# Pre-scaled adjacency masks with column fusion on the vector engine, two-tile total trees, and a re-derived exponent chain on the tensor engine

A Trainium2 kernel in raw Bass, reviewed for correctness before it was run.

## The reference

~~~python
import numpy as np
import jax
import jax.numpy as jnp
def _softmax(x, axis=-1):
    return jax.nn.softmax(x, axis=axis)
def _gelu(x):
    return jax.nn.gelu(x, approximate=True)
def _silu(x):
    return jax.nn.silu(x)
def _sigmoid(x):
    return jax.nn.sigmoid(x)
def _layernorm(x, axis=-1, eps=1e-05):
    m = jnp.mean(x, axis=axis, keepdims=True)
    v = jnp.var(x, axis=axis, keepdims=True)
    return (x - m) / jnp.sqrt(v + eps)
def _scatter_add(tgt, idx, src, axis=0):
    return tgt.at[idx].add(src)
def _segment_sum(src, seg, n):
    return jax.ops.segment_sum(src, seg, n)
kernel_name = 'mk_adj_preln_d1_adj_r2_474416'
def setup_inputs(seed: int=0):
    np.random.seed(seed)
    _w = jnp.asarray
    def _rec_inputs():
        import jax
        import jax.numpy as jnp
        _gk = jax.random.key(seed)
        x = -9.806e-05 + 1 * jax.random.normal(jax.random.fold_in(_gk, 1), (4096, 64), jnp.float32)
        _a = jax.random.bernoulli(jax.random.fold_in(_gk, 2), 0.00390625, (4096, 4096))
        _af = _a.astype(jnp.float32)
        adj = _af
        return (x, adj)
    x, adj = _rec_inputs()
    def _L0_gnn_setup():
        import jax, jax.numpy as jnp
        import numpy as np
        N, D_IN, D_OUT = (4096, 64, 64)
        MAX_NEIGH = 100
        DECAY = 0.5
        key = jax.random.key(seed)
        k1, k2, k3, k4 = jax.random.split(key, 4)
        stdv = 1.0 / np.sqrt(D_OUT)
        inputs = {'input': jax.random.normal(k1, (N, D_IN), dtype=jnp.float32), 'adj': jax.random.randint(k2, (N, N), 0, 2).astype(jnp.float32), 'weight': jax.random.uniform(k3, (D_IN, D_OUT), minval=-stdv, maxval=stdv, dtype=jnp.float32), 'bias': jax.random.uniform(k4, (D_OUT,), minval=-stdv, maxval=stdv, dtype=jnp.float32)}
        return inputs
    _L0_gnn_all = _L0_gnn_setup()
    _L0_gnn_in = {k: v for k, v in _L0_gnn_all.items() if k in ('weight', 'bias')}
    del _L0_gnn_all
    return {'x': x, 'adj': adj, 'L0_gnn_weight': _L0_gnn_in['weight'], 'L0_gnn_bias': _L0_gnn_in['bias']}
def reference(x, adj, L0_gnn_weight, L0_gnn_bias):
    import jax
    import jax.numpy as jnp
    def _L0_gnn_ref(input, adj, weight, bias):
        import jax, jax.numpy as jnp
        import numpy as np
        N, D_IN, D_OUT = (4096, 64, 64)
        MAX_NEIGH = 100
        DECAY = 0.5
        support = input @ weight
        mask = (adj != 0).astype(support.dtype)
        rank = jnp.cumsum(mask, axis=1)
        deg = rank[:, -1:]
        k = jnp.minimum(deg, float(MAX_NEIGH))
        pos = rank - (deg - k)
        w = mask * jnp.where(pos > 0, DECAY ** (k - pos), 0.0)
        out = w @ support + bias
        return out
    h = jnp.maximum(_layernorm(x, axis=-1), 0.0)
    x = x + _L0_gnn_ref(h, adj, L0_gnn_weight, L0_gnn_bias)
    return x
_drawn_inputs = setup_inputs
def setup_inputs(seed=0):
    import zlib
    import numpy as np
    out = dict(_drawn_inputs(seed))
    spreads = {}
    factors = {}
    for name, (base, spread) in spreads.items():
        noise = np.random.default_rng([zlib.crc32(name.encode()), seed]).standard_normal(out[name].shape)
        drawn = base * np.exp(spread * noise) if base else spread * noise
        out[name] = jnp.asarray(drawn.astype(out[name].dtype))
    for name, factor in factors.items():
        out[name] = (out[name] * factor).astype(out[name].dtype)
    return out
~~~

## The kernel before

This version passed the check below.

~~~python
import concourse.bass as bass
from concourse import mybir
from contextlib import ExitStack
def gnn_decay_kernel(nc, x, adj, weight, bias, out):
    fp32 = mybir.dt.float32
    bf16 = mybir.dt.bfloat16
    i16 = mybir.dt.int16
    ALU = mybir.AluOpType
    ACT = mybir.ActivationFunctionType
    AX = mybir.AxisListType
    N, D = x.shape
    P = 128
    T = N // P
    NT = N // P
    GT = 4
    NG = NT // GT
    NC = GT
    LAG = T // 2
    AHEAD = 5
    TURN = 8
    MAX_NEIGH = 100
    STEP = 128.0
    OWN = MAX_NEIGH * STEP
    SCALE = 2.0 ** (127 - MAX_NEIGH)
    EPS = 1e-5
    LEVELS = T.bit_length() - 1
    RND = 4
    RT = T // RND
    ROUNDS = range(RND - 1, -1, -1)
    adj_t = adj.rearrange("(n q) j -> n q j", q=P)
    out_p = out.rearrange("(m k q) d -> m q k d", q=P, k=2)
    ctx = ExitStack()
    with ctx:
        def sb(name, shape, dt):
            return ctx.enter_context(nc.sbuf_tensor(name, shape, dt))
        def pb(name, shape, dt):
            return ctx.enter_context(nc.psum_tensor(name, shape, dt))
        def sem(name):
            return ctx.enter_context(nc.semaphore(name))
        adj_f = sb("adj_f", [P, GT, N], fp32)
        masks = sb("masks", [P, 2, GT, N], bf16)
        part_sums = [sb(f"part_sums{l}", [P, P, T >> (l + 1)], bf16) for l in range(LEVELS - 1)]
        totals = sb("totals", [P, 2, GT, P], bf16)
        totals_t = sb("totals_t", [P, 2, GT, P], bf16)
        w_t = sb("w_t", [P, NC, 2, P], bf16)
        support = sb("support", [P, T, 3, D], bf16)
        x_rows = sb("x_rows", [P, NT, D], fp32)
        xb = x_rows
        bias_b = sb("bias_b", [P, D], fp32)
        sum_a = sb("sum_a", [P, 2, D], fp32)
        sum_b = sb("sum_b", [P, 2, D], fp32)
        x_cols = sb("x_cols", [P, T, D], fp32)
        cen = sb("cen", [P, T, D], fp32)
        h = x_cols
        h_t = sb("h_t", [P, T // 2, P], fp32)
        rest = sb("rest", [P, T, D], fp32)
        sq = rest
        row_sum = sb("row_sum", [P, T], fp32)
        mean = sb("mean", [P, T], fp32)
        sq_sum = sb("sq_sum", [P, T], fp32)
        var_eps = sb("var_eps", [P, T], fp32)
        std, rough, newton_a, newton_b = (sb(n, [P, T], fp32) for n in ("std", "rough", "newton_a", "newton_b"))
        rstd = sb("rstd", [P, T], fp32)
        w2 = sb("w2", [P, P], fp32)
        ident_f = sb("ident_f", [P, P], fp32)
        ident = sb("ident", [P, P], bf16)
        diag_own = sb("diag_own", [P, P], bf16)
        diag_past = sb("diag_past", [P, P], bf16)
        behind = sb("behind", [P, P], bf16)
        chain = [pb(f"chain{c}", [P, 512], fp32) for c in range(NC)]
        acc = pb("acc", [P, 2, 2, 512], fp32)
        x_loaded = sem("x_loaded")
        rows_loaded = sem("rows_loaded")
        weight_loaded = sem("weight_loaded")
        adj_loaded = [sem(f"adj_loaded{k}") for k in range(GT)]
        zeroed = sem("zeroed")
        w2_zeroed = sem("w2_zeroed")
        consts_ready = sem("consts_ready")
        ln_step = sem("ln_step")
        sum_ready = sem("sum_ready")
        mean_ready = sem("mean_ready")
        cen_ready = sem("cen_ready")
        sq_ready = sem("sq_ready")
        std_ready = sem("std_ready")
        h_ready = sem("h_ready")
        h_turned = sem("h_turned")
        h_t_ready = sem("h_t_ready")
        support_ps_ready = sem("support_ps_ready")
        high_ready = sem("high_ready")
        rest_ready = sem("rest_ready")
        low_ready = sem("low_ready")
        middle_ready = sem("middle_ready")
        mask_ready = sem("mask_ready")
        halved = sem("halved")
        totals_ready = sem("totals_ready")
        totals_turned = sem("totals_turned")
        totals_t_ready = sem("totals_t_ready")
        chain_ready = [sem(f"chain_ready{c}") for c in range(NC)]
        w_ready = [sem(f"w_ready{c}") for c in range(NC)]
        w_used = [sem(f"w_used{c}") for c in range(NC)]
        low_added = sem("low_added")
        middle_added = sem("middle_added")
        rows_done = sem("rows_done")
        stored = sem("stored")
        block = ctx.enter_context(nc.Block())
        @block.sync
        def _(sp):
            sp.dma_start(x_cols[:, :, :], x.rearrange("(p t) d -> p t d", t=T)).then_inc(x_loaded, 16)
            for k in range(GT):
                sp.dma_start(adj_f[:, k, :], adj_t[k]).then_inc(adj_loaded[k], 16)
            with sp.Fori(1, NG) as g:
                for k in range(GT):
                    sp.wait_ge(mask_ready, GT * g + (k + 1 - GT))
                    sp.dma_start(adj_f[:, k, :], adj_t[GT * g + k]).then_inc(adj_loaded[k], 16)
            with sp.Fori(0, 2 * NG) as q:
                sp.wait_ge(rows_done, q + 2)
                sp.dma_start(out_p[q], xb[:, bass.ds(2 * q, 2), :]).then_inc(stored, 16)
            sp.wait_ge(stored, 16 * 2 * NG)
        @block.gpsimd
        def _(pool):
            nc.gpsimd.memset(w2[:, :], 0.0).then_inc(w2_zeroed, 1)
            nc.gpsimd.memset(ident_f[:, :], 0.0).then_inc(zeroed, 1)
            nc.gpsimd.memset(ident[:, :], 0.0).then_inc(zeroed, 1)
            nc.gpsimd.memset(diag_own[:, :], 0.0).then_inc(zeroed, 1)
            nc.gpsimd.memset(diag_past[:, :], 0.0).then_inc(zeroed, 1)
            nc.gpsimd.memset(behind[:, :], -STEP).then_inc(zeroed, 1)
            pool.wait_ge(zeroed, 5)
            for m, value in ((ident_f, 1.0), (ident, 1.0), (diag_own, OWN), (diag_past, -(OWN + STEP))):
                nc.gpsimd.affine_select(out=m[:, :], in_=m[:, :], compare_op=ALU.not_equal, fill=value, base=0,
                                        pattern=[[-1, P]], channel_multiplier=1).then_inc(consts_ready, 1)
            nc.gpsimd.affine_select(out=behind[:, :], in_=behind[:, :], compare_op=ALU.is_gt, fill=0.0, base=0,
                                    pattern=[[-1, P]], channel_multiplier=1).then_inc(consts_ready, 1)
            pool.wait_ge(mean_ready, 1)
            nc.gpsimd.tensor_tensor(cen[:, :, :], x_cols[:, :, :], mean[:, :].unsqueeze(2).to_broadcast([P, T, D]),
                                    ALU.subtract).then_inc(cen_ready, 1)
            pool.wait_ge(ln_step, 7)
            pool.wait_ge(cen_ready, 1)
            for r in ROUNDS:
                ts = slice(r * RT, (r + 1) * RT)
                nc.gpsimd.tensor_tensor(h[:, ts, :], cen[:, ts, :],
                                        rstd[:, ts].unsqueeze(2).to_broadcast([P, RT, D]),
                                        ALU.mult).then_inc(h_ready, 1)
            for n, r in enumerate(ROUNDS):
                ts = slice(r * RT, (r + 1) * RT)
                pool.wait_ge(middle_ready, n + 1)
                nc.gpsimd.tensor_tensor(support[:, ts, 2, :], rest[:, ts, :], support[:, ts, 1, :],
                                        ALU.subtract).then_inc(low_ready, 1)
            pool.wait_ge(rows_loaded, 32)
            nc.gpsimd.tensor_tensor(xb[:, :, :], x_rows[:, :, :],
                                    bias_b[:, :].unsqueeze(1).to_broadcast([P, NT, D]),
                                    ALU.add).then_inc(rows_done, 1)
        @block.scalar
        def _(act):
            act.wait_ge(w2_zeroed, 1)
            act.dma_start(w2[0:D, 0:D], weight).then_inc(weight_loaded, 16)
            act.dma_start(w2[D:2 * D, D:2 * D], weight).then_inc(weight_loaded, 16)
            act.dma_start(bias_b[:, :], bias.rearrange("(a d) -> a d", a=1).to_broadcast([P, D]))\
               .then_inc(rows_loaded, 16)
            act.wait_ge(cen_ready, 1)
            nc.scalar.activation(sq[:, :, :], cen[:, :, :], ACT.Square).then_inc(sq_ready, 1)
            act.wait_ge(ln_step, 2)
            nc.scalar.activation(std[:, :], var_eps[:, :], ACT.Sqrt).then_inc(std_ready, 1)
            def turn_h(n):
                r = ROUNDS[n]
                act.wait_ge(h_turned, n + 1)
                nc.scalar.activation(h_t[:, 4 * r:4 * r + 4, :],
                                     acc[:, 1, n % 2, :].rearrange("p (a b) -> p a b", a=4),
                                     ACT.Relu).then_inc(h_t_ready, 1)
            def high_part(n):
                r = ROUNDS[n]
                act.wait_ge(support_ps_ready, n + 1)
                nc.scalar.activation(support[:, r * RT:(r + 1) * RT, 0, :],
                                     chain[2 + n % 2][:, :].rearrange("p (t d) -> p t d", d=D),
                                     ACT.Copy, scale=SCALE).then_inc(high_ready, 1)
            def middle_part(n):
                ts = slice(ROUNDS[n] * RT, (ROUNDS[n] + 1) * RT)
                act.wait_ge(rest_ready, n + 1)
                nc.scalar.activation(support[:, ts, 1, :], rest[:, ts, :], ACT.Copy).then_inc(middle_ready, 1)
            for n in range(RND + 2):
                if n < RND:
                    turn_h(n)
                if 1 <= n <= RND:
                    high_part(n - 1)
                if n >= 2:
                    middle_part(n - 2)
                if n == RND - 1:
                    act.dma_start(x_rows[:, :, :], x.rearrange("(n q) d -> q n d", q=P)).then_inc(rows_loaded, 16)
            def weigh(c, n, slot, reuse):
                act.wait_ge(chain_ready[c], n + 1)
                if reuse:
                    act.wait_ge(w_used[c], n - 1)
                nc.scalar.activation(w_t[:, c, slot, :].bitcast(i16), chain[c][:, :P],
                                     ACT.Relu).then_inc(w_ready[c], 1)
            STEPS = NG * T
            START = LAG + TURN
            for n in range(START):
                for c in range(NC):
                    m = n - LAG * (c // 2)
                    if m >= 0:
                        weigh(c, m, m % 2, m >= 2)
            with act.Fori(0, (STEPS - START) // TURN) as u:
                for n in range(TURN):
                    for c in range(NC):
                        weigh(c, TURN * u + (START + n - LAG * (c // 2)), n % 2, True)
            for n in range(STEPS, STEPS + LAG):
                for c in (2, 3):
                    weigh(c, n - LAG, n % 2, True)
        @block.vector
        def _(dve):
            dve.wait_ge(x_loaded, 16)
            nc.vector.reduce_sum(row_sum[:, :], x_cols[:, :, :], AX.X).then_inc(sum_ready, 1)
            dve.wait_ge(sum_ready, 1)
            nc.vector.tensor_scalar(mean[:, :], row_sum[:, :], 1.0 / D, None, ALU.mult).then_inc(mean_ready, 1)
            def mask(v, i, h2):
                b, k, g = i // 2 % 2, i % 2 * 2 + h2, i // 2
                dve.wait_ge(adj_loaded[k], 32 * v + 16 * (g + 1))
                if g >= 2:
                    dve.wait_ge(chain_ready[k], 2 * T * v + T * (g - 1))
                nc.vector.tensor_scalar(masks[:, b, k, :], adj_f[:, k, :], 0.0, None,
                                        ALU.not_equal).then_inc(mask_ready, 1)
            def total(v, i, h2):
                b, k, n = i // 2 % 2, i % 2 * 2 + h2, 2 * i + h2
                dve.wait_ge(mask_ready, 8 * v + (n + 1))
                src = masks[:, b, k, :].rearrange("q (p t) -> q p t", t=T)
                for l in range(LEVELS):
                    half = T >> (l + 1)
                    if l:
                        dve.wait_ge(halved, 8 * (LEVELS - 1) * v + ((LEVELS - 1) * n + l))
                    if half > 1:
                        nc.vector.tensor_tensor(part_sums[l][:, :, :], src[:, :, 0:half], src[:, :, half:2 * half],
                                                ALU.add).then_inc(halved, 1)
                        src = part_sums[l]
                    else:
                        nc.vector.tensor_tensor(totals[:, b, k, :], src[:, :, 0], src[:, :, 1],
                                                ALU.add).then_inc(totals_ready, 1)
            def turn_out(v, i):
                b, p = i // 2 % 2, i % 2
                dve.wait_ge(totals_turned, 4 * v + (i + 1))
                nc.vector.tensor_copy(totals_t[:, b, 2 * p:2 * p + 2, :],
                                      acc[:, b, p, 6 * D:6 * D + P].bitcast(bf16).rearrange("p (k i) -> p k i", k=2))\
                    .then_inc(totals_t_ready, 1)
            def combine(v, i):
                b, p = i // 2 % 2, i % 2
                for c in (2 * p, 2 * p + 1):
                    dve.wait_ge(w_used[c], 2 * T * v + T * (i // 2 + 1))
                part = acc[:, b, p, 0:6 * D].rearrange("q (k s d) -> q k s d", k=2, s=3)
                rows = xb[:, bass.ds(8 * v + 2 * i, 2), :]
                nc.vector.tensor_tensor(sum_a[:, :, :], part[:, :, 2, :], rows, ALU.add).then_inc(low_added, 1)
                dve.wait_ge(low_added, 4 * v + (i + 1))
                nc.vector.tensor_tensor(sum_b[:, :, :], part[:, :, 1, :], sum_a[:, :, :],
                                        ALU.add).then_inc(middle_added, 1)
                dve.wait_ge(middle_added, 4 * v + (i + 1))
                nc.vector.tensor_tensor(rows, part[:, :, 0, :], sum_b[:, :, :], ALU.add).then_inc(rows_done, 1)
            def rest_part(n):
                ts = slice(ROUNDS[n] * RT, (ROUNDS[n] + 1) * RT)
                dve.wait_ge(high_ready, n + 1)
                nc.vector.scalar_tensor_tensor(
                    out=rest[:, ts, :], in0=chain[2 + n % 2][:, :].rearrange("p (t d) -> p t d", d=D), scalar=SCALE,
                    in1=support[:, ts, 0, :], op0=ALU.mult, op1=ALU.subtract).then_inc(rest_ready, 1)
            def rstd_rows():
                dve.wait_ge(sq_ready, 1)
                nc.vector.reduce_sum(sq_sum[:, :], sq[:, :, :], AX.X).then_inc(ln_step, 1)
                dve.wait_ge(ln_step, 1)
                nc.vector.tensor_scalar(var_eps[:, :], sq_sum[:, :], 1.0 / D, EPS, ALU.mult, ALU.add)\
                    .then_inc(ln_step, 1)
                dve.wait_ge(std_ready, 1)
                nc.vector.reciprocal(rough[:, :], std[:, :]).then_inc(ln_step, 1)
                dve.wait_ge(ln_step, 3)
                nc.vector.tensor_tensor(newton_a[:, :], rough[:, :], rough[:, :], ALU.mult).then_inc(ln_step, 1)
                dve.wait_ge(ln_step, 4)
                nc.vector.tensor_tensor(newton_b[:, :], newton_a[:, :], var_eps[:, :], ALU.mult).then_inc(ln_step, 1)
                dve.wait_ge(ln_step, 5)
                nc.vector.tensor_scalar(newton_a[:, :], newton_b[:, :], -0.5, 1.5, ALU.mult, ALU.add)\
                    .then_inc(ln_step, 1)
                dve.wait_ge(ln_step, 6)
                nc.vector.tensor_tensor(rstd[:, :], newton_a[:, :], rough[:, :], ALU.mult).then_inc(ln_step, 1)
            mask(0, 0, 0)
            rstd_rows()
            total(0, 0, 0)
            mask(0, 0, 1)
            total(0, 0, 1)
            rest_part(0)
            rest_part(1)
            turn_out(0, 0)
            rest_part(2)
            rest_part(3)
            def pair(v, i):
                mask(v, i, 0)
                total(v, i, 0)
                if i >= 4:
                    combine(v, i - 4)
                mask(v, i, 1)
                total(v, i, 1)
                turn_out(v, i)
            for i in (1, 2, 3):
                pair(0, i)
            dve.wait_ge(rows_done, 1)
            with dve.Fori(0, NG // 2 - 1) as v:
                for i in (4, 5, 6, 7):
                    pair(v, i)
            for i in range(4):
                combine(NG // 2 - 1, i)
        @block.tensor
        def _(pe):
            pe.wait_ge(consts_ready, 5)
            def turn_h(n):
                pe.wait_ge(h_ready, n + 1)
                if n >= 2:
                    pe.wait_ge(h_t_ready, n - 1)
                for q in range(4):
                    t = ROUNDS[n] * RT + 2 * q
                    last = nc.tensor.transpose(acc[:, 1, n % 2, q * P:(q + 1) * P],
                                               h[:, t:t + 2, :].rearrange("p t d -> p (t d)"), ident_f[:, :])
                last.then_inc(h_turned, 1)
            def make_support(n):
                pe.wait_ge(h_t_ready, n + 1)
                if n >= 2:
                    pe.wait_ge(rest_ready, n - 1)
                for q in range(4):
                    last = nc.tensor.matmul(chain[2 + n % 2][:, q * P:(q + 1) * P], h_t[:, 4 * ROUNDS[n] + q, :],
                                            w2[:, :], start=True, stop=True)
                last.then_inc(support_ps_ready, 1)
            pe.wait_ge(weight_loaded, 32)
            for n in range(RND + 1):
                if n < RND:
                    turn_h(n)
                if n:
                    make_support(n - 1)
            def turn_totals(u, j, p):
                q = 2 * j + p
                pe.wait_ge(totals_ready, 8 * u + 2 * (q + 1))
                if q >= 3:
                    pe.wait_ge(rows_done, 4 * u + (q - 2))
                for k in (2 * p, 2 * p + 1):
                    at = 6 * D + k % 2 * P // 2
                    last = nc.tensor.transpose(acc[:, j % 2, p, at:at + P // 2].bitcast(bf16), totals[:, j % 2, k, :],
                                               ident[:, :])
                last.then_inc(totals_turned, 1)
            def columns(b, c, s):
                return masks[:, b, c, :].rearrange("q (p t) -> q p t", t=T)[:, :, T - 1 - s]
            def count(u, j, c, s):
                b = j % 2
                if s == 0:
                    pe.wait_ge(totals_t_ready, 4 * u + (2 * j + c // 2 + 1))
                if not (isinstance(u, int) and u == 0 and j == 0 and s == 0):
                    pe.wait_ge(w_ready[c], 2 * T * u + (T * j + s))
                if s == 0:
                    nc.tensor.matmul(chain[c][:, :P], behind[:, :], totals_t[:, b, c, :],
                                     start=True, stop=False, skip_group_check=True)
                else:
                    nc.tensor.matmul(chain[c][:, :P], columns(b, c, s - 1), diag_past[:, :],
                                     start=False, stop=False, skip_group_check=True)
                nc.tensor.matmul(chain[c][:, :P], columns(b, c, s), diag_own[:, :],
                                 start=False, stop=True, skip_group_check=True).then_inc(chain_ready[c], 1)
            def product(b, c, s):
                at = c % 2 * 3 * D
                nc.tensor.matmul(acc[:, b, c // 2, at:at + 3 * D], w_t[:, c, s % 2, :],
                                 support[:, T - 1 - s, :, :].rearrange("p s d -> p (s d)"),
                                 start=(s == 0 and c % 2 == 0), stop=(s == T - 1),
                                 skip_group_check=True).then_inc(w_used[c], 1)
            def beat(u, j, c, s, first):
                count(u, j, c, s)
                if s:
                    if first and c < 2 and (s - 1) % RT == 0:
                        pe.wait_ge(low_ready, (s - 1) // RT + 1)
                    product(j % 2, c, s - 1)
                elif not first:
                    product(1 - j % 2, c, T - 1)
            def group(u, j, first, after):
                for s in range(T):
                    if s == LAG - AHEAD:
                        turn_totals(u, j, 1)
                    if s == T - AHEAD and after:
                        turn_totals(u, j + 1, 0)
                    if s == LAG and first:
                        pe.wait_ge(rest_ready, RND)
                    for c in (0, 1):
                        beat(u, j, c, s, first)
                    for c in (2, 3):
                        if s >= LAG:
                            beat(u, j, c, s - LAG, first)
                        elif not first:
                            beat(u, j - 1, c, s + T - LAG, False)
            turn_totals(0, 0, 0)
            group(0, 0, True, True)
            with pe.Fori(0, NG // 2 - 1) as u:
                for j in (1, 2):
                    group(u, j, False, True)
            group(0, NG - 1, False, False)
            for c in (0, 1):
                pe.wait_ge(w_ready[c], NG * T)
                product(1, c, T - 1)
            for s in range(T - LAG, T):
                for c in (2, 3):
                    beat(0, NG - 1, c, s, False)
            for c in (2, 3):
                pe.wait_ge(w_ready[c], NG * T)
                product(1, c, T - 1)
_INS = ["x", "adj", "L0_gnn_weight", "L0_gnn_bias"]
def kernel(**inputs):
    import numpy as np
    import concourse.bacc as bacc
    from concourse import mybir as mb
    from concourse.bass_utils import run_bass_kernel_spmd
    nc = bacc.Bacc("TRN2", target_bir_lowering=False, num_devices=1)
    arrays, args = {}, []
    for name in _INS:
        a = np.ascontiguousarray(inputs[name])
        arrays[f"in_{name}"] = a
        args.append(nc.dram_tensor(f"in_{name}", a.shape, mb.dt.from_np(a.dtype), kind="ExternalInput").ap())
    shape = inputs["x"].shape
    args.append(nc.dram_tensor("out_0", shape, mb.dt.float32, kind="ExternalOutput").ap())
    gnn_decay_kernel(nc, *args)
    r = run_bass_kernel_spmd(nc, [arrays], core_ids=[0])
    return r.results[0]["out_0"]
~~~

## The change

The masks now hold OWN (2^14) instead of 1, so the identity serves as the "own" operand and all chain constants are divided by OWN; a constant matmul of `offset` and `ones` at step 0 restores the cut-off at 100 neighbours. For the last eight steps of each group, the vector engine folds "own minus past" into the mask columns in place, so the tensor engine issues one counting matmul instead of two. The halving tree for the block totals handles two row tiles per instruction. The three combine additions are spread between tree levels so that dependent vector instructions do not wait back to back.

~~~diff
--- before.py
+++ after.py
@@ -19,9 +19,10 @@
     AHEAD = 5
     TURN = 8
     MAX_NEIGH = 100
     STEP = 128.0
-    OWN = MAX_NEIGH * STEP
+    OWN = 128 * STEP
+    FUSED = 8
     SCALE = 2.0 ** (127 - MAX_NEIGH)
     EPS = 1e-5
     LEVELS = T.bit_length() - 1
     RND = 4
@@ -38,9 +39,9 @@
         def sem(name):
             return ctx.enter_context(nc.semaphore(name))
         adj_f = sb("adj_f", [P, GT, N], fp32)
         masks = sb("masks", [P, 2, GT, N], bf16)
-        part_sums = [sb(f"part_sums{l}", [P, P, T >> (l + 1)], bf16) for l in range(LEVELS - 1)]
+        part_sums = [sb(f"part_sums{l}", [P, 2 * P, T >> (l + 1)], bf16) for l in range(LEVELS - 1)]
         totals = sb("totals", [P, 2, GT, P], bf16)
         totals_t = sb("totals_t", [P, 2, GT, P], bf16)
         w_t = sb("w_t", [P, NC, 2, P], bf16)
         support = sb("support", [P, T, 3, D], bf16)
@@ -63,11 +64,12 @@
         rstd = sb("rstd", [P, T], fp32)
         w2 = sb("w2", [P, P], fp32)
         ident_f = sb("ident_f", [P, P], fp32)
         ident = sb("ident", [P, P], bf16)
-        diag_own = sb("diag_own", [P, P], bf16)
         diag_past = sb("diag_past", [P, P], bf16)
         behind = sb("behind", [P, P], bf16)
+        ones = sb("ones", [P, P], bf16)
+        offset = sb("offset", [P, P], bf16)
         chain = [pb(f"chain{c}", [P, 512], fp32) for c in range(NC)]
         acc = pb("acc", [P, 2, 2, 512], fp32)
         x_loaded = sem("x_loaded")
         rows_loaded = sem("rows_loaded")
@@ -91,8 +93,9 @@
         low_ready = sem("low_ready")
         middle_ready = sem("middle_ready")
         mask_ready = sem("mask_ready")
         halved = sem("halved")
+        fused = sem("fused")
         totals_ready = sem("totals_ready")
         totals_turned = sem("totals_turned")
         totals_t_ready = sem("totals_t_ready")
         chain_ready = [sem(f"chain_ready{c}") for c in range(NC)]
@@ -120,13 +123,14 @@
         def _(pool):
             nc.gpsimd.memset(w2[:, :], 0.0).then_inc(w2_zeroed, 1)
             nc.gpsimd.memset(ident_f[:, :], 0.0).then_inc(zeroed, 1)
             nc.gpsimd.memset(ident[:, :], 0.0).then_inc(zeroed, 1)
-            nc.gpsimd.memset(diag_own[:, :], 0.0).then_inc(zeroed, 1)
             nc.gpsimd.memset(diag_past[:, :], 0.0).then_inc(zeroed, 1)
-            nc.gpsimd.memset(behind[:, :], -STEP).then_inc(zeroed, 1)
-            pool.wait_ge(zeroed, 5)
-            for m, value in ((ident_f, 1.0), (ident, 1.0), (diag_own, OWN), (diag_past, -(OWN + STEP))):
+            nc.gpsimd.memset(behind[:, :], -STEP / OWN).then_inc(zeroed, 1)
+            nc.gpsimd.memset(ones[:, :], 1.0).then_inc(consts_ready, 1)
+            nc.gpsimd.memset(offset[:, :], -(OWN - MAX_NEIGH * STEP) / P).then_inc(consts_ready, 1)
+            pool.wait_ge(zeroed, 4)
+            for m, value in ((ident_f, 1.0), (ident, 1.0), (diag_past, -(OWN + STEP) / OWN)):
                 nc.gpsimd.affine_select(out=m[:, :], in_=m[:, :], compare_op=ALU.not_equal, fill=value, base=0,
                                         pattern=[[-1, P]], channel_multiplier=1).then_inc(consts_ready, 1)
             nc.gpsimd.affine_select(out=behind[:, :], in_=behind[:, :], compare_op=ALU.is_gt, fill=0.0, base=0,
                                     pattern=[[-1, P]], channel_multiplier=1).then_inc(consts_ready, 1)
@@ -215,43 +219,54 @@
                 b, k, g = i // 2 % 2, i % 2 * 2 + h2, i // 2
                 dve.wait_ge(adj_loaded[k], 32 * v + 16 * (g + 1))
                 if g >= 2:
                     dve.wait_ge(chain_ready[k], 2 * T * v + T * (g - 1))
-                nc.vector.tensor_scalar(masks[:, b, k, :], adj_f[:, k, :], 0.0, None,
-                                        ALU.not_equal).then_inc(mask_ready, 1)
-            def total(v, i, h2):
-                b, k, n = i // 2 % 2, i % 2 * 2 + h2, 2 * i + h2
-                dve.wait_ge(mask_ready, 8 * v + (n + 1))
-                src = masks[:, b, k, :].rearrange("q (p t) -> q p t", t=T)
-                for l in range(LEVELS):
-                    half = T >> (l + 1)
-                    if l:
-                        dve.wait_ge(halved, 8 * (LEVELS - 1) * v + ((LEVELS - 1) * n + l))
-                    if half > 1:
-                        nc.vector.tensor_tensor(part_sums[l][:, :, :], src[:, :, 0:half], src[:, :, half:2 * half],
-                                                ALU.add).then_inc(halved, 1)
-                        src = part_sums[l]
-                    else:
-                        nc.vector.tensor_tensor(totals[:, b, k, :], src[:, :, 0], src[:, :, 1],
-                                                ALU.add).then_inc(totals_ready, 1)
+                nc.vector.tensor_scalar(masks[:, b, k, :], adj_f[:, k, :], 0.0, OWN,
+                                        ALU.not_equal, ALU.mult).then_inc(mask_ready, 1)
+            def tiles(i):
+                b, p = i // 2 % 2, i % 2
+                return masks[:, b, 2 * p:2 * p + 2, :].rearrange("q k (p t) -> q (k p) t", t=T)
+            def halve(v, i, l):
+                b, p = i // 2 % 2, i % 2
+                half = T >> (l + 1)
+                if l:
+                    dve.wait_ge(halved, 4 * (LEVELS - 1) * v + ((LEVELS - 1) * i + l))
+                    src = part_sums[l - 1]
+                else:
+                    dve.wait_ge(mask_ready, 8 * v + 2 * (i + 1))
+                    src = tiles(i)
+                if half > 1:
+                    nc.vector.tensor_tensor(part_sums[l][:, :, :], src[:, :, 0:half], src[:, :, half:2 * half],
+                                            ALU.add).then_inc(halved, 1)
+                else:
+                    nc.vector.tensor_tensor(totals[:, b, 2 * p:2 * p + 2, :].rearrange("q k p -> q (k p)"),
+                                            src[:, :, 0], src[:, :, 1], ALU.add).then_inc(totals_ready, 1)
+            def fuse(i):
+                m = tiles(i)
+                nc.vector.scalar_tensor_tensor(out=m[:, :, 0:FUSED], in0=m[:, :, 1:FUSED + 1],
+                                               scalar=-(OWN + STEP) / OWN, in1=m[:, :, 0:FUSED], op0=ALU.mult,
+                                               op1=ALU.add).then_inc(fused, 1)
             def turn_out(v, i):
                 b, p = i // 2 % 2, i % 2
                 dve.wait_ge(totals_turned, 4 * v + (i + 1))
                 nc.vector.tensor_copy(totals_t[:, b, 2 * p:2 * p + 2, :],
                                       acc[:, b, p, 6 * D:6 * D + P].bitcast(bf16).rearrange("p (k i) -> p k i", k=2))\
                     .then_inc(totals_t_ready, 1)
-            def combine(v, i):
+            def combine(v, i, part):
                 b, p = i // 2 % 2, i % 2
-                for c in (2 * p, 2 * p + 1):
-                    dve.wait_ge(w_used[c], 2 * T * v + T * (i // 2 + 1))
-                part = acc[:, b, p, 0:6 * D].rearrange("q (k s d) -> q k s d", k=2, s=3)
+                ps = acc[:, b, p, 0:6 * D].rearrange("q (k s d) -> q k s d", k=2, s=3)
                 rows = xb[:, bass.ds(8 * v + 2 * i, 2), :]
-                nc.vector.tensor_tensor(sum_a[:, :, :], part[:, :, 2, :], rows, ALU.add).then_inc(low_added, 1)
-                dve.wait_ge(low_added, 4 * v + (i + 1))
-                nc.vector.tensor_tensor(sum_b[:, :, :], part[:, :, 1, :], sum_a[:, :, :],
-                                        ALU.add).then_inc(middle_added, 1)
-                dve.wait_ge(middle_added, 4 * v + (i + 1))
-                nc.vector.tensor_tensor(rows, part[:, :, 0, :], sum_b[:, :, :], ALU.add).then_inc(rows_done, 1)
+                if part == 0:
+                    for c in (2 * p, 2 * p + 1):
+                        dve.wait_ge(w_used[c], 2 * T * v + T * (i // 2 + 1))
+                    nc.vector.tensor_tensor(sum_a[:, :, :], ps[:, :, 2, :], rows, ALU.add).then_inc(low_added, 1)
+                if part == 1:
+                    dve.wait_ge(low_added, 4 * v + (i + 1))
+                    nc.vector.tensor_tensor(sum_b[:, :, :], ps[:, :, 1, :], sum_a[:, :, :],
+                                            ALU.add).then_inc(middle_added, 1)
+                if part == 2:
+                    dve.wait_ge(middle_added, 4 * v + (i + 1))
+                    nc.vector.tensor_tensor(rows, ps[:, :, 0, :], sum_b[:, :, :], ALU.add).then_inc(rows_done, 1)
             def rest_part(n):
                 ts = slice(ROUNDS[n] * RT, (ROUNDS[n] + 1) * RT)
                 dve.wait_ge(high_ready, n + 1)
                 nc.vector.scalar_tensor_tensor(
@@ -275,32 +290,39 @@
                 dve.wait_ge(ln_step, 6)
                 nc.vector.tensor_tensor(rstd[:, :], newton_a[:, :], rough[:, :], ALU.mult).then_inc(ln_step, 1)
             mask(0, 0, 0)
             rstd_rows()
-            total(0, 0, 0)
             mask(0, 0, 1)
-            total(0, 0, 1)
+            for l in range(LEVELS):
+                halve(0, 0, l)
             rest_part(0)
             rest_part(1)
             turn_out(0, 0)
             rest_part(2)
             rest_part(3)
+            fuse(0)
             def pair(v, i):
                 mask(v, i, 0)
-                total(v, i, 0)
+                mask(v, i, 1)
+                halve(v, i, 0)
                 if i >= 4:
-                    combine(v, i - 4)
-                mask(v, i, 1)
-                total(v, i, 1)
+                    fuse(i)
+                for l in range(1, LEVELS):
+                    halve(v, i, l)
+                    if i >= 4 and l <= 3:
+                        combine(v, i - 4, l - 1)
                 turn_out(v, i)
+                if i < 4:
+                    fuse(i)
             for i in (1, 2, 3):
                 pair(0, i)
             dve.wait_ge(rows_done, 1)
             with dve.Fori(0, NG // 2 - 1) as v:
                 for i in (4, 5, 6, 7):
                     pair(v, i)
             for i in range(4):
-                combine(NG // 2 - 1, i)
+                for part in range(3):
+                    combine(NG // 2 - 1, i, part)
         @block.tensor
         def _(pe):
             pe.wait_ge(consts_ready, 5)
             def turn_h(n):
@@ -327,9 +349,9 @@
                 if n:
                     make_support(n - 1)
             def turn_totals(u, j, p):
                 q = 2 * j + p
-                pe.wait_ge(totals_ready, 8 * u + 2 * (q + 1))
+                pe.wait_ge(totals_ready, 4 * u + (q + 1))
                 if q >= 3:
                     pe.wait_ge(rows_done, 4 * u + (q - 2))
                 for k in (2 * p, 2 * p + 1):
                     at = 6 * D + k % 2 * P // 2
@@ -343,15 +365,19 @@
                 if s == 0:
                     pe.wait_ge(totals_t_ready, 4 * u + (2 * j + c // 2 + 1))
                 if not (isinstance(u, int) and u == 0 and j == 0 and s == 0):
                     pe.wait_ge(w_ready[c], 2 * T * u + (T * j + s))
+                if s == T - FUSED:
+                    pe.wait_ge(fused, 4 * u + (2 * j + c // 2 + 1))
                 if s == 0:
                     nc.tensor.matmul(chain[c][:, :P], behind[:, :], totals_t[:, b, c, :],
                                      start=True, stop=False, skip_group_check=True)
-                else:
+                    nc.tensor.matmul(chain[c][:, :P], offset[:, :], ones[:, :],
+                                     start=False, stop=False, skip_group_check=True)
+                elif s < T - FUSED:
                     nc.tensor.matmul(chain[c][:, :P], columns(b, c, s - 1), diag_past[:, :],
                                      start=False, stop=False, skip_group_check=True)
-                nc.tensor.matmul(chain[c][:, :P], columns(b, c, s), diag_own[:, :],
+                nc.tensor.matmul(chain[c][:, :P], columns(b, c, s), ident[:, :],
                                  start=False, stop=True, skip_group_check=True).then_inc(chain_ready[c], 1)
             def product(b, c, s):
                 at = c % 2 * 3 * D
                 nc.tensor.matmul(acc[:, b, c // 2, at:at + 3 * D], w_t[:, c, s % 2, :],
~~~

## The check

The check is the build for the chip, then a run in the instruction-level simulator with its race detector on. The run must end, and the outputs must be finite and agree with the reference within bounds. The ways it can end:

A. it passes
B. a data race: two accesses to the same memory (SBUF, PSUM or DRAM) that nothing orders, a PSUM bank conflict among them
C. a semaphore race: a wait that different increments can meet, or an increment or clear that is not ordered with a wait and can change what the wait sees
D. deadlock or hang: instructions wait on each other for ever, whether the build finds the cycle, the simulator stops, or the run times out
E. NaN or inf turns up in an output or on the way
F. wrong values: finite, but they differ from the reference by more than the check allows
G. a read of memory that was never written or still holds another tile's data, or an access out of bounds
H. the build refuses the kernel: no space, an operand or instruction that the hardware rules do not allow, or a check of the builder such as low-precision accumulation
I. the chip stops the program with an error

## The review, before the run

**Numerics.**
- OWN is 16384. `diag_past` is -(1+1/128), `behind` is -1/128 and `offset` is -3584/128 = -28; all are exact in bf16.
- Totals are at most 32·2^14, which is also exact.
- A set entry gives 16384 - 3584 - 128·after = 128·(100 - after), the old value. A clear entry is at most -3584, and Relu makes it 0.
- Fused columns take only 0, 16384, -16512 and -128, all exact in bf16.

**Fusion indices.**
- Step s uses column 31-s as own and 32-s as past. Columns 0..7 are steps 31..24, matching `s < T - FUSED` and the wait at `s == T - FUSED`.
- Step 23 reads columns 8 and 9, and neither is rewritten. Step 24 folds in the raw column 8.
- In place, element t reads t and t+1 and writes t. Ascending order is right, and a two-source operation has no two-port mode to split the stream.

**masks.**
- `halve(v, i, 0)` waits `mask_ready` ≥ 8v+2(i+1), so `fuse` reads finished masks.
- For i ≥ 4, `fuse` follows that halving with no wait. This is write-after-read on one in-order engine; later levels read only `part_sums`.
- For i < 4, `fuse` runs while PE reads columns 8..31 of the same rows. The bytes are disjoint: columns 0..7 are the first 16 bytes of each 64-byte block. A byte-exact race check accepts this.
- Reuse two groups later waits `chain_ready[k]`, whose last increments follow PE's `fused` wait.

**Counts.**
- `fused`: one per pair, 16 in all. PE waits 4u+2j+c//2+1, at most 16.
- `totals_ready`: now one per pair, and the wait is 4u+q+1.
- `halved`: four per pair, 16 per trip, matching `4 * (LEVELS - 1) * v`.
- `zeroed`: four memsets, wait 4.

**Least trusted place: `pe.wait_ge(consts_ready, 5)`.**
- There are now six increments: `ones`, `offset`, three in the loop, then `behind`. The wait passes before `behind` is selected.
- `behind` is first read in `count` at s=0. Before that, PE waits `h_ready` up to 4 in `turn_h`, and those increments come from later GpSimd instructions.
- Each GpSimd core works in order, so completion of an `h` multiply implies that the `behind` select has completed. The earlier kernel already relied on such ordering: four unwaited multiplies feed `h_ready` waits of 1 to 4. The miscount is covered.

**Deadlock.**
- `fuse(0)` and `fuse(1)` need nothing from PE steps at or beyond their own waits. At group 1, s=8, chains 2 and 3 need `fused` ≥ 2, given in pair 1.
- At group 1, s=24, PE needs 3, given in pair 2. At group 2, s=24, PE needs 5, given early in pair 4.
- Pair 4 needs `chain_ready[0]` and `chain_ready[1]` ≥ 32 (end of group 0) and `w_used` ≥ 32 (group 1, s=0). Its `turn_out` is met at group 1, s=27, after `rows_done` ≥ 2 from its own combine. The loop repeats this with constant offsets.

**PSUM.** The combine parts still follow `w_used`, and PE re-enters the bank only after `rows_done`. The extra step-0 matmul uses start=False after start=True on the same columns of the same bank, so it accumulates. The Trainium skill's PSUM page gives this rule.

**Space.** `part_sums` doubles to 15360 bytes. The total is 210560 bytes per partition. The Trainium skill's SBUF page leaves about 208 KiB (212992), so it fits with some 2.4 KB spare.

**Operands.** `q k (p t) -> q (k p) t` merges strides 4096 and 32·128, which agree. All two-input vector operands start at partition 0.

Remaining doubt: how strictly the detector treats the unwaited write after `halve`, the interleaved columns, and the short constant wait.

A 77%, B 11%, C 3%, D 2%, E 0.5%, F 2.5%, G 1%, H 2.5%, I 0.5%

Forecast: A

## The result

The version failed with a data race.

~~~text
RaceCondition: Single-core race (core 0)
WRITE(masks) without proper synchronization with prior op READ(masks) which is DVE instruction #52, but this WRITE is only synchronized with DVE instructions through #51.
Prior Instruction I-745 : DVE TensorTensor wait:S[mask_ready]>=R[DVE_tmp_742] out=[dt.bfloat16@part_sums0_set:[[4096, 128], [1, 4096]]] in=[dt.bfloat16@masks_set:[[32768, 128], [32, 256], [1, 16]], dt.bfloat16@masks_set+16:[[32768, 128], [32, 256], [1, 16]]] op=AluOpType.add  update:S[halved]++1
Current Instruction I-746 : DVE TensorScalarPtr out=[dt.bfloat16@masks_set:[[32768, 128], [32, 256], [1, 8]]] in=[dt.bfloat16@masks_set+1:[[32768, 128], [32, 256], [1, 8]], -1.0078125, dt.bfloat16@masks_set:[[32768, 128], [32, 256], [1, 8]]] op0=AluOpType.mult reverse0=False op1=AluOpType.add reverse1=False apply_transpose=False is_tensor_scalar_addr=False is_scalar_tensor_tensor=True is_tensor_tensor_scan=False negate_second_output=False  update:S[fused]++1
~~~

## The repair

A later version passed the same check. Against the failing version:

~~~diff
--- before.py
+++ after.py
@@ -303,12 +303,11 @@
             def pair(v, i):
                 mask(v, i, 0)
                 mask(v, i, 1)
-                halve(v, i, 0)
-                if i >= 4:
-                    fuse(i)
-                for l in range(1, LEVELS):
+                for l in range(LEVELS):
                     halve(v, i, l)
-                    if i >= 4 and l <= 3:
+                    if i >= 4 and l == 1:
+                        fuse(i)
+                    if i >= 4 and 1 <= l <= 3:
                         combine(v, i - 4, l - 1)
                 turn_out(v, i)
                 if i < 4:
~~~

## Why

**The fault.** In `pair`, for i >= 4, these lines stand next to each other:

`halve(v, i, 0)`
`if i >= 4:`
`    fuse(i)`

At level 0, `halve` reads columns 0..31 of each 32-column block of `masks`, through `src = tiles(i)`. `fuse` then writes columns 0..7 of the same blocks, through `out=m[:, :, 0:FUSED]`. `fuse` contains no wait at all. The write overlaps the read, and no semaphore wait separates the two.

**Counting to the message.** Counting DVE compute instructions from 1, without the waits:
- the row sum, the mean and the first mask are 1 to 3;
- `rstd_rows()` is 4 to 10, and the second mask is 11;
- five levels are 12 to 16;
- two `rest_part`, `turn_out`, two `rest_part` and `fuse(0)` are 17 to 22;
- pairs 1, 2 and 3 have nine instructions each and end at 49.

In the first loop trip, pair 4 issues its masks as 50 and 51, `halve(0, 4, 0)` as 52 and `fuse(4)` as 53.

The last DVE wait before `fuse(4)` is `dve.wait_ge(mask_ready, 8 * v + 2 * (i + 1))`. With v = 0 and i = 4 it asks for 10, and the tenth mask is instruction 51. The engine has therefore observed its own work only through 51, while the conflicting read is 52. That is the message: "only synchronized with DVE instructions through #51".

The access patterns agree. I-745 reads runs of 16 at offsets 0 and 16, and I-746 writes runs of 8 at offset 0. For i = 4, b = 0 and p = 0, so the view starts at offset 0.

**Why the earlier fusions pass.** For i < 4, `fuse` comes after all five levels. Their `halved` waits have by then observed the level-0 add.

**The repair.** The effective change is that `fuse(i)` moves behind `halve(v, i, 1)`, under `if i >= 4 and l == 1:`. That call first executes `dve.wait_ge(halved, 4 * (LEVELS - 1) * v + ((LEVELS - 1) * i + l))`. LEVELS is 5, so for v = 0, i = 4, l = 1 the value is 17. Pairs 0 to 3 give 16 increments, and the seventeenth comes from `halve(0, 4, 0)`, the reader of `masks`. Because each trip adds 16 to both sides, the relation holds on every trip, and for i = 5, 6 and 7 alike.

This cures the missing order and does not merely silence the check. The increment belongs to the reading instruction, and the engine waits for it before the write. No new wait was needed.

The merge into `for l in range(LEVELS)` keeps the order of the levels. The added `1 <=` in the combine condition is bookkeeping for that merge: at l = 0 the call would have `part` = -1 and match no branch. Neither removes the race.

**Not touched by the repair.** `pe.wait_ge(consts_ready, 5)` against six increments, the merged two-tile views, and PE reading columns 8..31 beside the early `fuse` all stand unchanged in the version that passed.

**Not settled.** The check stopped at the first pair it found, so no run shows pairs 5 to 7 or the later trips of the failing version reporting the same. They have the same shape by reading. Whether any value would have come out wrong is not run.

## On a chip

Nothing shown settles harm on a chip. The Trainium skill's VectorE page measures stale data for a same-engine read after write without a semaphore, and says that an instruction which is not held may start before the pipe has emptied, but it gives no measurement of a write after a read. The engine's queue is in order and `fuse` writes each element only after reading that element's own inputs, so the earlier add may well have fetched its columns first, which would leave only the checker objecting; that is inference.

## The review in hindsight

The review found the exact pair and then closed it wrongly: "For i ≥ 4, `fuse` follows that halving with no wait. This is write-after-read on one in-order engine; later levels read only `part_sums`." It assumed without a check that program order on one engine counts as ordering for a write after a read. The step about `part_sums` is true but beside the point, since level 0 itself is the reader.

The code gave the assumption no support. The earlier kernel puts a wait between dependent vector steps, including `dve.wait_ge(ln_step, 5)` before `newton_a`, which the instruction that writes `newton_b` has just read, is overwritten. That wait also serves the read of `newton_b`, so it does not by itself show that a write after a read needs one. Asking which increment of the level-0 add the engine had observed before `fuse` gives none: the last wait was on `mask_ready`, and the first `halved` wait comes one call later.

The closing doubt names "the unwaited write after `halve`", yet B got 11% and the title of least trusted place went to `consts_ready`, which the passing version keeps. The counts, fusion indices and deadlock tracing are consistent with that pass.

## What to carry to other kernels

When an in-place update is added to a buffer in a kernel with hand-written semaphores, list the last reader of that buffer on the same engine too, and find the wait or explicit drain that shows that reader complete before the write. Program order on one engine did not satisfy the race detector here for a write after a read. When an instruction is moved between others to fill time, check which wait it now stands behind; here, one call later, an existing wait ordered the read before the write.
